# A change to a kernel

A Trainium2 kernel in raw Bass. Each change is traced through the code before it is run; then its result is given, and at the end why.

## The inputs

From the reference program:

~~~python
kernel_name = 'mk_cond_resid_d4_seqx_r2_4bebe5'
~~~

The reference program's inputs, by name, type and shape:

~~~text
x: float32 [32, 128, 2048]
cond_128: float32 [32, 128]
fside_S_0: float32 [128]
L0_cond_W0: float32 [128, 128]
L0_cond_b0: float32 [128]
L0_cond_W1: float32 [128, 128]
L0_cond_b1: float32 [128]
L0_cond_W2: float32 [128, 8]
L0_cond_b2: float32 [8]
L0_cond_weight: float32 [8, 128, 128, 1]
L0_cond_bias_k: float32 [8, 128]
L1_cond_weight: float32 [128, 32, 9]
L1_cond_c_weight: float32 [128, 128]
L2_cond_W0: float32 [128, 128]
L2_cond_b0: float32 [128]
L2_cond_W1: float32 [128, 128]
L2_cond_b1: float32 [128]
L2_cond_W2: float32 [128, 8]
L2_cond_b2: float32 [8]
L2_cond_weight: float32 [8, 128, 128, 1]
L2_cond_bias_k: float32 [8, 128]
L3_cond_W0: float32 [128, 128]
L3_cond_b0: float32 [128]
L3_cond_W1: float32 [128, 128]
L3_cond_b1: float32 [128]
L3_cond_W2: float32 [128, 8]
L3_cond_b2: float32 [8]
L3_cond_weight: float32 [8, 128, 128, 1]
L3_cond_bias_k: float32 [8, 128]
~~~

## The kernel

This version passes the check below. Parts that the changes do not touch are left out, as marked.

~~~python
from contextlib import ExitStack
import concourse.bass as bass
from concourse import mybir
F32 = mybir.dt.float32
F32R = mybir.dt.float32r
ALU = mybir.AluOpType
ACT = mybir.ActivationFunctionType
AX_X = mybir.AxisListType.X
P = 128
B = 32
L = 2048
K = 8
PH = 4
G = 4
CG = P // G
T = L // PH
TAPS = 9
SHIFTS = 3
NL = 3
OG = 16
NOG = P // OG
# ... lines 22 to 37 stand in the diff
        self.known = isinstance(i, int)
        self.u = BODY * i + r if self.known else None
    def has(self, lead):
        return not self.known or 0 <= self.u + lead < UNITS
    def is_first(self, lead, unit=0):
        return self.known and self.u + lead == unit
    def quarter(self, lead):
        return (self.r + lead) % PH
    def side(self, lead):
        return (self.r + lead) % 2
    def pair_side(self, lead):
        return (self.r + lead) // PH % 2
    def count(self, per, lead, extra=0):
        return self.i * (BODY * per) + (per * (self.r + lead) + extra)
    def uses(self, per, lead, extra=0):
        return self.i * (BODY // 2 * per) + (per * ((self.r + lead) // 2) + extra)
    def pairs(self, per, lead, extra=0):
        return self.i * (BODY // PH * per) + (per * ((self.r + lead) // PH) + extra)
# ... lines 56 to 61 stand in the diff
    with eng.Fori(LOOP_FROM // BODY, (LOOP_TO + 1) // BODY) as i:
        for r in range(BODY):
# ... lines 64 to 71 stand in the diff
        def sem(name):
            return ctx.enter_context(nc.semaphore(name))
        def two(name, shape, dt=F32):
            return [sb(f"{name}{j}", shape, dt) for j in range(2)]
        x_sb = two("x_sb", [P, PAIR, T])
        x_hi = two("x_hi", [P, PAIR, T], F32R)
        x_lo = two("x_lo", [P, PAIR, T], F32R)
        x1_chan = two("x1_chan", [P, PAIR, T])
        x1_poly = two("x1_poly", [P, G, PAIR, T])
        x1_hi = two("x1_hi", [P, PAIR, T + 2], F32R)
        x1_lo = two("x1_lo", [P, PAIR, T + 2], F32R)
        x2_poly = two("x2_poly", [P, PAIR, T])
        x2_chan = two("x2_chan", [P, PH, PAIR, T])
        x2_hi = two("x2_hi", [P, PAIR, T], F32R)
        x2_lo = two("x2_lo", [P, PAIR, T], F32R)
        y_sb = two("y_sb", [P, PAIR, T])
# ... lines 88 to 90 left out
        m_lo = two("m_lo", [P, PAIR, P], F32R)
        cur = two("cur", [P, COLS])
        a0_all = sb("a0_all", [P, B, P])
        m_all = sb("m_all", [P, B, P])
        conv_hi = sb("conv_hi", [P, G, SHIFTS, P], F32R)
        conv_lo = sb("conv_lo", [P, G, SHIFTS, P], F32R)
        c0_all = sb("c0_all", [P, B + PAIR])
        c2_all = sb("c2_all", [P, B])
# ... lines 99 to 121 stand in the diff
        lsub = sb("lsub", [B, NL, K])
        lexp = sb("lexp", [B, NL, K])
# ... lines 124 to 143 stand in the diff
            return ctx.enter_context(nc.psum_tensor(name, [P, PAIR, 512], F32))
        l0_ps = banks("l0_ps")
        cv_ps = banks("cv_ps")
# ... lines 147 to 153 stand in the diff
        remap1 = [sem(f"remap1_{j}") for j in range(2)]
# ... lines 155 to 161 stand in the diff
        mix_out = sem("mix_out")
        bias_out = sem("bias_out")
        m_made = sem("m_made")
        m_out = sem("m_out")
        e_out = sem("e_out")
        zero_cols = sem("zero_cols")
        zero_consts = sem("zero_consts")
        conv_split = sem("conv_split")
        cur_set = sem("cur_set")
        a0_split = sem("a0_split")
        m_split = sem("m_split")
        x_hi_done = sem("x_hi_done")
        x_lo_done = sem("x_lo_done")
        l0_done = sem("l0_done")
        x1_out = sem("x1_out")
        x1_hi_done = sem("x1_hi_done")
        x1_lo_done = sem("x1_lo_done")
        conv_done = sem("conv_done")
        x2_out = sem("x2_out")
        x2_hi_done = sem("x2_hi_done")
        x2_lo_done = sem("x2_lo_done")
# ... lines 183 to 188 stand in the diff
            def load(s):
                wait(sp, x_lo_done, s.count(1, X_LOAD, -1))
# ... lines 191 to 220 stand in the diff
                    for p in range(PH):
                        sp.dma_start(x2_chan[s.pair_side(CONV)][CG * g:CG * (g + 1), p],
                                     x2_poly[j][CG * p:CG * (p + 1)]).then_inc(remap2[j], DMA)
            run_steps(sp, step, FIRST + 1)
            for j in range(2):
# ... lines 226 to 296 stand in the diff
                    for n, (w, a) in enumerate(((a0_hi, x_hi), (a0_lo, x_hi), (a0_hi, x_lo))):
                        mm = pe.matmul(l0_ps[:, k, 0:T], w[m][:, k, :], a[j][:, k, :], start=(n == 0), stop=(n == 2))
                    mm.then_inc(l0_done, 1)
            def convolve(s):
                pe.wait_ge(x1_lo_done, s.count(1, CONV, 1))
# ... lines 302 to 307 stand in the diff
                    n = 0
                    for sh in range(SHIFTS):
                        for w, a in ((conv_hi, x1_hi), (conv_lo, x1_hi), (conv_hi, x1_lo)):
                            mm = pe.matmul(cv_ps[:, k, 0:T], w[:, g, sh, :], a[j][:, k, sh:sh + T],
                                           start=(n == 0), stop=(n == 3 * SHIFTS - 1))
                            n += 1
                    mm.then_inc(conv_done, 1)
            def output(s):
                pe.wait_ge(x2_lo_done, s.count(1, OUTPUT, 1))
                if s.quarter(OUTPUT) == 0:
                    pe.wait_ge(m_split, s.pairs(2, OUTPUT, 2))
                j, m = s.side(OUTPUT), s.pair_side(OUTPUT)
                for k in range(PAIR):
                    wait(pe, y_out, s.count(2, OUTPUT, k - 1))
                    for n, (w, a) in enumerate(((m_hi, x2_hi), (m_lo, x2_hi), (m_hi, x2_lo))):
                        mm = pe.matmul(y_ps[:, k, 0:T], w[m][:, k, :], a[j][:, k, :], start=(n == 0), stop=(n == 2))
                    mm.then_inc(y_done, 1)
            def step(s):
                if s.has(LAYER0):
                    layer0(s)
                if s.has(CONV):
# ... lines 329 to 352 stand in the diff
                    act.wait_ge(cur_set, s.pairs(3, 0, 3 * 3))
                if s.has(LAYER0):
                    j = s.side(LAYER0)
                    wait(act, remap1[j], s.uses(ROWS_DMA, LAYER0))
                    if s.quarter(LAYER0) == 0:
                        wait(act, x1_lo_done, s.count(1, LAYER0, -PH))
                    if s.is_first(LAYER0, PH):
                        act.wait_ge(conv_split, 2)
                        act.wait_ge(mix_made, NL * NOG)
                    for k in range(PAIR):
                        act.wait_ge(l0_done, s.count(2, LAYER0, k + 1))
                        col = C_C0 + PAIR * (((s.r % PH) + LAYER0) // PH - 1) + k
                        nc.scalar.activation(x1_chan[j][:, k, :], l0_ps[:, k, 0:T], ACT.Identity,
                                             bias=c[:, col:col + 1]).then_inc(x1_out, 1)
# ... lines 367 to 373 left out
                if s.has(CONV):
                    j = s.side(CONV)
                    wait(act, remap2[j], s.uses(ROWS_DMA, CONV))
                    if s.quarter(CONV) == 0:
                        wait(act, x2_lo_done, s.count(1, CONV, -PH))
                    if s.is_first(CONV):
                        act.wait_ge(m_made, B // PAIR)
                    for k in range(PAIR):
                        act.wait_ge(conv_done, s.count(2, CONV, k + 1))
                        col = C_D + G * k + s.quarter(CONV)
                        nc.scalar.activation(x2_poly[j][:, k, :], cv_ps[:, k, 0:T], ACT.Identity,
                                             bias=c[:, col:col + 1]).then_inc(x2_out, 1)
                if s.has(OUTPUT):
                    j = s.side(OUTPUT)
                    wait(act, stored[j], s.uses(DMA, OUTPUT))
                    for k in range(PAIR):
                        act.wait_ge(y_done, s.count(2, OUTPUT, k + 1))
# ... lines 391 to 409 stand in the diff
                to = cur[s.pair_side(0)]
                base = s.pairs(PAIR, 0)
                for table, col, ahead, width, per in ((c0_all, C_C0, PAIR, 2 * PAIR, 1), (d_all, C_D, 0, PAIR, G),
                                                      (e_all, C_E, -2 * PAIR, 2 * PAIR, 1)):
                    lo, hi = 0, width
                    if s.known:
                        lo, hi = max(0, -(base + ahead)), min(width, B - (base + ahead))
                    if lo >= hi:
                        nc.gpsimd.memset(to[:, col:col + 1], 0.0).then_inc(cur_set, 1)
                        continue
                    src = table[:, bass.ds(base + (ahead + lo), hi - lo)]
                    dst = to[:, col + per * lo:col + per * hi]
                    if per > 1:
# ... lines 423 to 428 stand in the diff
                if s.known and s.u + PH > LAST:
                    return
                if s.is_first(0):
                    pool.wait_ge(e_out, B // PAIR)
                if not s.known:
                    pool.wait_ge(x1_out, s.count(2, LAYER0, 0))
                    pool.wait_ge(x2_out, s.count(2, CONV, 0))
                    pool.wait_ge(y_out, s.count(2, OUTPUT, 0))
                else:
                    for done, lead in ((x1_out, LAYER0), (x2_out, CONV), (y_out, OUTPUT)):
                        wait(pool, done, 2 * min(s.u + lead, UNITS))
                set_cur(ahead)
            set_cur(Step(-1, 0))
            run_steps(pool, step, -BODY)
        @block.vector
        def _(dve):
# ... lines 445 to 492 stand in the diff
                wait(dve, l0_done, s.count(2, X_SPLIT, -2))
                nc.vector.tensor_copy(x_hi[j][:], x_sb[j][:]).then_inc(x_hi_done, 1)
                dve.wait_ge(x_hi_done, s.count(1, X_SPLIT, 1))
                nc.vector.tensor_tensor(x_lo[j][:], x_sb[j][:], x_hi[j][:].bitcast(F32),
                                        ALU.subtract).then_inc(x_lo_done, 1)
            def split_weights(s, lead, every, hi, lo, done, reader):
                m = s.pair_side(lead)
                src = every[:, bass.ds(s.pairs(PAIR, lead), PAIR), :]
                wait(dve, reader, s.count(2, lead, -2 * PH))
                nc.vector.tensor_scalar(hi[m][:], src, 1.0, None, ALU.mult).then_inc(done, 1)
                dve.wait_ge(done, s.pairs(2, lead, 1))
                nc.vector.tensor_tensor(lo[m][:], src, hi[m][:].bitcast(F32), ALU.subtract).then_inc(done, 1)
            def step(s):
                if s.has(X1_SPLIT):
# ... lines 507 to 512 left out
                    dve.wait_ge(x1_hi_done, s.count(1, X1_SPLIT, 1))
                    nc.vector.tensor_tensor(x1_lo[j][:, :, 1:T + 1], x1_poly[m][:, g],
                                            x1_hi[j][:, :, 1:T + 1].bitcast(F32), ALU.subtract).then_inc(x1_lo_done, 1)
# ... lines 516 to 520 left out
                if s.has(X2_SPLIT):
                    j, m, p = s.side(X2_SPLIT), s.pair_side(X2_SPLIT), s.quarter(X2_SPLIT)
                    if p == 0:
                        if s.is_first(X2_SPLIT):
                            dve.wait_ge(m_out, B // PAIR)
                        split_weights(s, X2_SPLIT, m_all, m_hi, m_lo, m_split, y_done)
                        for h in range(2):
                            dve.wait_ge(remap2[h], s.uses(ROWS_DMA, X2_SPLIT, 2 * ROWS_DMA))
                    dve.wait_ge(x2_hi_done, s.count(1, X2_SPLIT, 1))
# ... lines 530 to 597 stand in the diff
    from concourse.bass_utils import run_bass_kernel_spmd
    a = {n: np.asarray(v) for n, v in inputs.items()}
    layers = ("L0", "L2", "L3")
    def stack(name, axis):
        return np.stack([a[f"{n}_cond_{name}"] for n in layers], axis=axis)
    taps = a["L1_cond_weight"].reshape(G, CG, CG, TAPS)
    conv = np.zeros((PH, CG, G, SHIFTS, PH, CG), np.float32)
# ... lines 605 to 608 left out
                if 0 <= k < TAPS:
                    conv[q, :, :, s, p, :] = taps[:, :, :, k].transpose(2, 0, 1)
    def by_phase(m):
        m = m.reshape(m.shape[0], G, 1, CG)
        return np.broadcast_to(m, (m.shape[0], G, PH, CG)).reshape(m.shape[0], G, P)
    def by_columns(m):
        return m.reshape(K, NOG, OG, P).transpose(0, 2, 1, 3).reshape(K * OG, NOG, P)
# ... lines 616 to 631 stand in the diff
    for name in _INS:
        v = np.ascontiguousarray(laid[name])
        arrays[f"in_{name}_dram"] = v
        args.append(nc.dram_tensor(f"in_{name}_dram", v.shape, mybir.dt.from_np(v.dtype), kind="ExternalInput").ap())
    args.append(nc.dram_tensor("out_dram", (B, P, PH, T), F32, kind="ExternalOutput").ap())
    cond_resid_kernel(nc, *args)
    got = run_bass_kernel_spmd(nc, [arrays], core_ids=[0]).results[0]["out_dram"]
    return np.ascontiguousarray(got.transpose(0, 1, 3, 2)).reshape(B, P, L)
~~~

## The check

Each version is built for the chip and then run in the instruction-level simulator with its race detector on. The run must end, and the outputs must be finite and agree with the reference within bounds. A version can fail by a data race, a semaphore race, a deadlock, NaN or inf, wrong values, a read of memory that it has not written, or a refusal by the build. The simulator fills memory that was never written with NaN and refuses most reads of bytes that still belong to an earlier tile.

## Change 1, to the kernel above

~~~diff
--- before.py
+++ after.py
@@ -22,16 +22,16 @@
 DMA = 16
 PAIR = 2
 UNITS = B // PAIR * PH
-X_LOAD, X_SPLIT, LAYER0, X1_SPLIT, CONV, X2_SPLIT, OUTPUT, STORE = 7, 6, 5, 1, 0, -5, -6, -7
+X_LOAD, X_SPLIT, LAYER0, X1_SPLIT, CONV, X2_SPLIT, OUTPUT, STORE = 8, 7, 6, 1, 0, -5, -6, -7
 FIRST, LAST = -X_LOAD, UNITS - 1 - STORE
 BODY = 8
 LOOP_FROM, LOOP_TO = 2 * BODY, UNITS - BODY - 1
 C_C0, C_D, C_E = 0, 4, 12
 COLS = 16
-ERF_P = [-2.72614225801306e-10, 2.77068142495902e-08, -2.10102402082508e-06, -5.69250639462346e-05,
-         -7.34990630326855e-04, -2.95459980854025e-03, -1.60960333262415e-02]
-ERF_Q = [-1.45660718464996e-05, -2.13374055278905e-04, -1.68282697438203e-03, -7.37332916720468e-03,
-         -1.42647390514189e-02]
+N_COND, N_W0, N_B0, N_B1 = 0, B, B + NL * P, B + NL * P + NL
+N_W1 = N_B1 + NL
+N_W2 = N_W1 + NL * P
+NET_COLS = N_W2 + NL * K
 class Step:
     def __init__(self, i, r):
         self.i, self.r = i, r
@@ -56,6 +56,14 @@
 def wait(eng, semaphore, value):
     if not isinstance(value, int) or value > 0:
         eng.wait_ge(semaphore, value)
+def share(s, total, first, end):
+    if not s.known or not first <= s.u < end:
+        return range(0)
+    return range(total * (s.u - first) // (end - first), total * (s.u + 1 - first) // (end - first))
+def mixes_of(s):
+    return [NOG + n for n in share(s, (NL - 1) * NOG, -LAYER0, -LAYER0 // 2)]
+def pairs_of(s):
+    return share(s, B // PAIR, -LAYER0 // 2, 0)
 def run_steps(eng, body, first=FIRST):
     for u in range(first, LOOP_FROM):
         body(Step(u // BODY, u % BODY))
@@ -64,8 +72,7 @@
             body(Step(i, r))
     for u in range(LOOP_TO + 1, LAST + 1):
         body(Step(u // BODY, u % BODY))
-def cond_resid_kernel(nc, x, cond_t, w0, w1, w2, b0, b1, b2, mix, bias0, bias2, bias3, conv, c_weight,
-                      fside, eye, mask, out):
+def cond_resid_kernel(nc, x, net, rows, consts, mix, bias, conv, c_weight, out):
     with ExitStack() as ctx:
         def sb(name, shape, dt=F32):
             return ctx.enter_context(nc.sbuf_tensor(name, shape, dt))
@@ -99,23 +106,12 @@
         c3_all = sb("c3_all", [P, B])
         d_all = sb("d_all", [P, B, G])
         e_all = sb("e_all", [P, B])
-        eye_sb = sb("eye_sb", [P, P])
-        cond_sb = sb("cond_sb", [P, B])
-        w2_sb = sb("w2_sb", [P, NL, K])
-        b0_sb = sb("b0_sb", [P, NL])
-        b1_sb = sb("b1_sb", [P, NL])
-        b2_sb = sb("b2_sb", [1, NL * K])
-        mask_sb = sb("mask_sb", [P, OG])
-        bias0_sb = sb("bias0_sb", [K, P])
-        bias2_sb = sb("bias2_sb", [K, P])
-        bias3_sb = sb("bias3_sb", [K, P])
-        fside_sb = sb("fside_sb", [1, G, P])
+        consts_sb = sb("consts_sb", [P, P + OG])
+        eye_sb, mask_sb = consts_sb[:, 0:P], consts_sb[:, P:P + OG]
+        rows_sb = sb("rows_sb", [1, NL * K + G * P])
+        b2_row, fside_row = rows_sb[:, 0:NL * K], rows_sb[:, NL * K:].rearrange("p (g m) -> p g m", g=G)
+        bias_sb = sb("bias_sb", [K, NL, P])
         ones_sb = sb("ones_sb", [1, B])
-        pre = sb("pre", [P, NL, B])
-        arg = sb("arg", [P, NL, B])
-        sq = sb("sq", [P, NL, B])
-        num = sb("num", [P, NL, B])
-        den = sb("den", [P, NL, B])
         hid0 = sb("hid0", [P, NL, B])
         hid1 = sb("hid1", [P, NL, B])
         lmax = sb("lmax", [B, NL])
@@ -124,20 +120,31 @@
         lsum = sb("lsum", [B, NL])
         linv = sb("linv", [B, NL])
         att = sb("att", [B, NL, K, OG])
+        att_hi = sb("att_hi", [P, NL, B], F32R)
+        att_lo = sb("att_lo", [P, NL, B])
         att_t = sb("att_t", [K, NL, B])
         def part(buf, pattern, at, size):
             return buf[:].rearrange(pattern)[:, at:at + size]
         late = (x1_poly[1], "p g b t -> p (g b t)")
         conv_f = part(*late, 0, G * SHIFTS * P).rearrange("p (g s m) -> p g s m", g=G, s=SHIFTS)
         cw_sb = part(*late, 1536, G * P).rearrange("p (g m) -> p g m", g=G)
-        spread = part(*late, 2048, NL * B * OG).rearrange("p (n b o) -> p n b o", n=NL, b=B)
-        last = (y_sb[0], "p b t -> p (b t)")
-        mix0_sb = part(*last, 0, NOG * P).rearrange("p (g m) -> p g m", g=NOG)
-        last = (y_sb[1], "p b t -> p (b t)")
-        w0_sb = part(*last, 0, NL * P).rearrange("p (n m) -> p n m", n=NL)
-        w1_sb = part(*last, NL * P, NL * P).rearrange("p (n m) -> p n m", n=NL)
-        mix23_sb = [part(buf, "p b t -> p (b t)", 0, NOG * P).rearrange("p (g m) -> p g m", g=NOG)
-                    for buf in x2_poly]
+        def halves(hi, lo, at):
+            return [b[:, at:at + B * OG].rearrange("p (b o) -> p b o", b=B) for b in (hi, lo)]
+        flat = "p b t -> p (b t)"
+        spare = [buf[1][:].rearrange(flat) for buf in (x1_hi, x1_lo)]
+        after_a0 = [buf[0][:].rearrange(flat) for buf in (x1_hi, x1_lo)]
+        spread = [halves(*spare, 0), halves(*spare, B * OG), halves(*after_a0, 0)]
+        def by_og(buf):
+            return part(buf, flat, 0, NOG * P).rearrange("p (g m) -> p g m", g=NOG)
+        mix_f = [by_og(y_sb[0]), by_og(x2_poly[0]), by_og(x2_poly[1])]
+        mix_parts = [(by_og(x1_hi[0]), by_og(x1_lo[0])), (by_og(x2_hi[0]), by_og(x2_lo[0])),
+                     (by_og(x2_hi[1]), by_og(x2_lo[1]))]
+        net_sb = part(y_sb[1], flat, 0, NET_COLS)
+        cond_sb = net_sb[:, N_COND:N_COND + B]
+        w0_sb = net_sb[:, N_W0:N_W0 + NL * P].rearrange("p (n m) -> p n m", n=NL)
+        w1_sb = net_sb[:, N_W1:N_W1 + NL * P].rearrange("p (n m) -> p n m", n=NL)
+        w2_sb = net_sb[:, N_W2:N_W2 + NL * K].rearrange("p (n k) -> p n k", n=NL)
+        b0_sb, b1_sb = net_sb[:, N_B0:N_B0 + NL], net_sb[:, N_B1:N_B1 + NL]
         a23_all = [buf[:].rearrange("p q b t -> p (q b t)").rearrange("p (n m) -> p n m", n=B)
                    for buf in x2_chan]
         def banks(name):
@@ -147,7 +154,9 @@
         y_ps = banks("y_ps")
         mix_ps = banks("mix_ps")
         net_loaded = sem("net_loaded")
-        mix_loaded = sem("mix_loaded")
+        net2_loaded = sem("net2_loaded")
+        consts_loaded = sem("consts_loaded")
+        mix_loaded = [sem(f"mix_loaded{n}") for n in range(NL)]
         bias_loaded = sem("bias_loaded")
         conv_loaded = sem("conv_loaded")
         x_loaded = [sem(f"x_loaded{j}") for j in range(2)]
@@ -155,7 +164,16 @@
         remap2 = [sem(f"remap2_{j}") for j in range(2)]
         stored = [sem(f"stored{j}") for j in range(2)]
         ones_set = sem("ones_set")
-        setup_step = sem("setup_step")
+        chain = sem("chain")
+        pool_chain = sem("pool_chain")
+        gelus = sem("gelus")
+        logits_less_max = sem("logits_less_max")
+        att_ready = sem("att_ready")
+        att_split = sem("att_split")
+        att_t_ready = sem("att_t_ready")
+        spread_hi = [sem(f"spread_hi{n}") for n in range(NL)]
+        spread_lo = [sem(f"spread_lo{n}") for n in range(NL)]
+        mix_split = [sem(f"mix_split{n}") for n in range(NL)]
         setup_pe = sem("setup_pe")
         exp_done = sem("exp_done")
         mix_made = sem("mix_made")
@@ -183,6 +201,8 @@
         y_done = sem("y_done")
         y_out = sem("y_out")
         ROWS_DMA = 4 * DMA
+        prep_ps = [mix_ps[:, 0, :], mix_ps[:, 1, :], cv_ps[:, 0, :], cv_ps[:, 1, :]]
+        RING = len(prep_ps)
         block = ctx.enter_context(nc.Block())
         @block.sync
         def _(sp):
@@ -191,30 +211,30 @@
                 sp.dma_start(x_sb[s.side(X_LOAD)][:],
                              x[bass.ds(s.pairs(PAIR, X_LOAD), PAIR), :, s.quarter(X_LOAD), :].rearrange(
                                  "b c t -> c b t")).then_inc(x_loaded[s.side(X_LOAD)], DMA)
-            for dst, src in ((cond_sb[:], cond_t), (w0_sb, w0), (b0_sb[:], b0), (w1_sb, w1), (b1_sb[:], b1),
-                             (w2_sb[:], w2), (b2_sb[:], b2)):
-                sp.dma_start(dst, src).then_inc(net_loaded, DMA)
-            for dst, src in ((eye_sb[:], eye), (mask_sb[:], mask), (mix0_sb, mix[:, 0]), (mix23_sb[0], mix[:, 1]),
-                             (mix23_sb[1], mix[:, 2])):
-                sp.dma_start(dst, src).then_inc(mix_loaded, DMA)
-            load(Step(-1, 1))
-            for dst, src in ((bias0_sb[:], bias0), (bias2_sb[:], bias2), (bias3_sb[:], bias3), (cw_sb, c_weight),
-                             (fside_sb[:], fside)):
-                sp.dma_start(dst, src).then_inc(bias_loaded, DMA)
+            sp.dma_start(net_sb[:, :N_W1], net[:, :N_W1]).then_inc(net_loaded, DMA)
+            sp.dma_start(net_sb[:, N_W1:], net[:, N_W1:]).then_inc(net2_loaded, DMA)
+            sp.dma_start(rows_sb[:], rows).then_inc(net2_loaded, DMA)
+            sp.dma_start(consts_sb[:], consts).then_inc(consts_loaded, DMA)
+            sp.dma_start(mix_f[0], mix[:, 0]).then_inc(mix_loaded[0], DMA)
+            load(Step(-1, 0))
+            sp.dma_start(bias_sb[:], bias).then_inc(bias_loaded, DMA)
+            sp.dma_start(cw_sb, c_weight).then_inc(bias_loaded, DMA)
+            for n in range(1, NL):
+                sp.dma_start(mix_f[n], mix[:, n]).then_inc(mix_loaded[n], DMA)
             sp.dma_start(conv_f, conv).then_inc(conv_loaded, DMA)
             def step(s):
                 if s.has(X_LOAD):
                     load(s)
-                if s.has(STORE):
-                    wait(sp, y_out, s.count(2, STORE, 2))
-                    sp.dma_start(out[bass.ds(s.pairs(PAIR, STORE), PAIR), :, s.quarter(STORE), :].rearrange(
-                        "b c t -> c b t"), y_sb[s.side(STORE)][:]).then_inc(stored[s.side(STORE)], DMA)
                 if s.has(LAYER0):
                     q, j = s.quarter(LAYER0), s.side(LAYER0)
                     wait(sp, x1_out, s.count(2, LAYER0, 2))
                     for g in range(G):
                         sp.dma_start(x1_poly[s.pair_side(LAYER0)][CG * q:CG * (q + 1), g],
                                      x1_chan[j][CG * g:CG * (g + 1)]).then_inc(remap1[j], DMA)
+                if s.has(STORE):
+                    wait(sp, y_out, s.count(2, STORE, 2))
+                    sp.dma_start(out[bass.ds(s.pairs(PAIR, STORE), PAIR), :, s.quarter(STORE), :].rearrange(
+                        "b c t -> c b t"), y_sb[s.side(STORE)][:]).then_inc(stored[s.side(STORE)], DMA)
                 if s.has(CONV):
                     g, j = s.quarter(CONV), s.side(CONV)
                     wait(sp, x2_out, s.count(2, CONV, 2))
@@ -226,71 +246,81 @@
                 sp.wait_ge(stored[j], DMA * (UNITS // 2))
         @block.tensor
         def _(pe):
-            pe.wait_ge(net_loaded, 7 * DMA)
+            pe.wait_ge(net_loaded, DMA)
             for n in range(NL):
-                mm = pe.matmul(y_ps[:, 0, B * n:B * (n + 1)], w0_sb[:, n, :], cond_sb[:], start=True, stop=True)
-            mm.then_inc(setup_pe, 1)
-            pe.wait_ge(setup_step, HID0)
+                pe.matmul(y_ps[:, 0, B * n:B * (n + 1)], w0_sb[:, n, :], cond_sb, start=True,
+                          stop=True).then_inc(setup_pe, 1)
+            pe.wait_ge(net2_loaded, 2 * DMA)
             for n in range(NL):
-                mm = pe.matmul(y_ps[:, 1, B * n:B * (n + 1)], w1_sb[:, n, :], hid0[:, n, :], start=True, stop=True)
-            mm.then_inc(setup_pe, 1)
+                pe.wait_ge(gelus, n + 1)
+                pe.matmul(y_ps[:, 1, B * n:B * (n + 1)], w1_sb[:, n, :], hid0[:, n, :], start=True,
+                          stop=True).then_inc(setup_pe, 1)
             logits = y_ps[0:B, 0, 128:128 + NL * K]
             pe.wait_ge(ones_set, 1)
-            pe.matmul(logits, ones_sb[:], b2_sb[:], start=True, stop=False, skip_group_check=True)
-            pe.wait_ge(setup_step, HID1)
+            pe.matmul(logits, ones_sb[:], b2_row, start=True, stop=False, skip_group_check=True)
             for n in range(NL):
+                pe.wait_ge(gelus, NL + n + 1)
                 mm = pe.matmul(logits[:, K * n:K * (n + 1)], hid1[:, n, :], w2_sb[:, n, :], start=False, stop=True,
                                skip_group_check=True)
             mm.then_inc(setup_pe, 1)
-            pe.wait_ge(mix_loaded, 5 * DMA)
-            pe.wait_ge(setup_step, ATT)
+            pe.wait_ge(consts_loaded, DMA)
+            pe.wait_ge(att_ready, 1)
             for n in range(NL):
-                pe.matmul(cv_ps[:, 0, B * n:B * (n + 1)], att[:, n].rearrange("b k o -> b (k o)"), eye_sb[0:B, 0:B],
-                          start=True, stop=True)
+                mm = pe.matmul(l0_ps[:, 0, B * n:B * (n + 1)], att[:, n].rearrange("b k o -> b (k o)"),
+                               eye_sb[0:B, 0:B], start=True, stop=True)
+            mm.then_inc(setup_pe, 1)
             for n in range(NL):
-                mm = pe.matmul(cv_ps[0:K, 1, B * n:B * (n + 1)], att[:, n, :, 0], eye_sb[0:B, 0:B], start=True,
+                mm = pe.matmul(l0_ps[0:K, 1, B * n:B * (n + 1)], att[:, n, :, 0], eye_sb[0:B, 0:B], start=True,
                                stop=True)
             mm.then_inc(setup_pe, 1)
-            def mixture(layer):
-                pe.wait_ge(setup_step, SPREAD[layer])
-                w = mix0_sb if layer == 0 else mix23_sb[layer - 1]
-                for o in range(NOG):
-                    n = NOG * layer + o
-                    wait(pe, mix_out, n - 1)
-                    pe.matmul(mix_ps[:, n % 2, :], w[:, o, :], spread[:, layer].rearrange("p b o -> p (b o)"),
-                              start=True, stop=True).then_inc(mix_made, 1)
-            def pair_products(first, end):
-                pe.wait_ge(mix_out, NL * NOG)
-                pe.wait_ge(bias_out, 4)
-                for m in range(first, end):
-                    wait(pe, m_out, m - 1)
-                    wait(pe, e_out, m - 1)
-                    ps = mix_ps[:, m % 2, :]
-                    for k in range(PAIR):
-                        n = PAIR * m + k
-                        pe.matmul(ps[:, P * k:P * (k + 1)], a23_all[0][:, n, :], a23_all[1][:, n, :],
-                                  start=True, stop=True)
-                        mm = pe.matmul(ps[:, PAIR * P + k:PAIR * P + k + 1], a23_all[1][:, n, :], c2_all[:, n:n + 1],
-                                       start=True, stop=True)
-                    mm.then_inc(m_made, 1)
+            def mixture(n):
+                layer, o = n // NOG, n % NOG
+                if o == 0:
+                    pe.wait_ge(mix_split[layer], 2)
+                    pe.wait_ge(spread_hi[layer], 1)
+                    pe.wait_ge(spread_lo[layer], 1)
+                wait(pe, mix_out, n + 1 - RING)
+                (w_hi, w_lo), (a_hi, a_lo) = mix_parts[layer], spread[layer]
+                for k, (w, a) in enumerate(((w_hi, a_hi), (w_lo, a_hi), (w_hi, a_lo))):
+                    mm = pe.matmul(prep_ps[n % RING], w[:, o, :], a.rearrange("p b o -> p (b o)"), start=(k == 0),
+                                   stop=(k == 2))
+                mm.then_inc(mix_made, 1)
+            def pair_product(m):
+                if m == 0:
+                    pe.wait_ge(mix_out, NL * NOG)
+                    pe.wait_ge(bias_out, 4)
+                wait(pe, m_out, m + 1 - RING)
+                wait(pe, e_out, m + 1 - RING)
+                ps = prep_ps[m % RING]
+                for k in range(PAIR):
+                    n = PAIR * m + k
+                    pe.matmul(ps[:, P * k:P * (k + 1)], a23_all[0][:, n, :], a23_all[1][:, n, :],
+                              start=True, stop=True)
+                    mm = pe.matmul(ps[:, PAIR * P + k:PAIR * P + k + 1], a23_all[1][:, n, :], c2_all[:, n:n + 1],
+                                   start=True, stop=True)
+                mm.then_inc(m_made, 1)
             def biases():
-                pe.wait_ge(bias_loaded, 5 * DMA)
+                pe.wait_ge(bias_loaded, 2 * DMA)
                 for g in range(G):
-                    pe.matmul(y_ps[:, 1, 128 + B * g:128 + B * (g + 1)], cw_sb[:, g, :], cond_sb[:], start=True,
+                    pe.matmul(y_ps[:, 1, 128 + B * g:128 + B * (g + 1)], cw_sb[:, g, :], cond_sb, start=True,
                               stop=False)
-                    pe.matmul(y_ps[:, 1, 128 + B * g:128 + B * (g + 1)], fside_sb[:, g, :], ones_sb[:],
+                    pe.matmul(y_ps[:, 1, 128 + B * g:128 + B * (g + 1)], fside_row[:, g, :], ones_sb[:],
                               start=False, stop=True)
-                pe.wait_ge(setup_step, ATT_T)
-                for n, b in enumerate((bias0_sb, bias2_sb, bias3_sb)):
-                    mm = pe.matmul(y_ps[:, 0, 256 + B * n:256 + B * (n + 1)], b[:], att_t[:, n, :], start=True,
-                                   stop=True)
+                pe.wait_ge(att_t_ready, 1)
+                for n in range(NL):
+                    mm = pe.matmul(y_ps[:, 0, 256 + B * n:256 + B * (n + 1)], bias_sb[:, n, :], att_t[:, n, :],
+                                   start=True, stop=True)
                 mm.then_inc(setup_pe, 1)
-            mixture(0)
+            for n in range(NOG):
+                mixture(n)
             biases()
             def layer0(s):
                 pe.wait_ge(x_lo_done, s.count(1, LAYER0, 1))
                 if s.quarter(LAYER0) == 0:
                     pe.wait_ge(a0_split, s.pairs(2, LAYER0, 2))
+                if s.is_first(LAYER0):
+                    pe.wait_ge(att_split, 2)
+                    pe.wait_ge(att_t_ready, 1)
                 j, m = s.side(LAYER0), s.pair_side(LAYER0)
                 for k in range(PAIR):
                     wait(pe, x1_out, s.count(2, LAYER0, k - 1))
@@ -302,6 +332,8 @@
                 if s.is_first(CONV):
                     pe.wait_ge(conv_split, 2)
                     pe.wait_ge(zero_cols, 4)
+                    pe.wait_ge(m_out, B // PAIR)
+                    pe.wait_ge(e_out, B // PAIR)
                 j, g = s.side(CONV), s.quarter(CONV)
                 for k in range(PAIR):
                     wait(pe, x2_out, s.count(2, CONV, k - 1))
@@ -329,24 +361,23 @@
                     convolve(s)
                 if s.has(OUTPUT):
                     output(s)
-                if s.is_first(LAYER0, 0):
-                    mixture(1)
-                if s.is_first(LAYER0, 1):
-                    mixture(2)
-                if s.is_first(LAYER0, 2):
-                    pair_products(0, B // PAIR // 2)
-                if s.is_first(LAYER0, 3):
-                    pair_products(B // PAIR // 2, B // PAIR)
+                for n in mixes_of(s):
+                    mixture(n)
+                for m in pairs_of(s):
+                    pair_product(m)
             run_steps(pe, step)
         @block.scalar
         def _(act):
-            act.wait_ge(setup_step, LSUB)
+            for layer, (bias, to) in enumerate(((b0_sb, hid0), (b1_sb, hid1))):
+                act.wait_ge(setup_pe, NL * (layer + 1))
+                for n in range(NL):
+                    nc.scalar.activation(to[:, n, :], y_ps[:, layer, B * n:B * (n + 1)], ACT.Gelu,
+                                         bias=bias[:, n:n + 1]).then_inc(gelus, 1)
+            act.wait_ge(logits_less_max, 1)
             nc.scalar.activation(lexp[:], lsub[:], ACT.Exp).then_inc(exp_done, 1)
-            def m_evacuate(first, end):
-                for m in range(first, end):
-                    act.wait_ge(m_made, m + 1)
-                    nc.scalar.activation(m_all[:, PAIR * m:PAIR * (m + 1), :].rearrange("p n m -> p (n m)"),
-                                         mix_ps[:, m % 2, 0:PAIR * P], ACT.Identity).then_inc(m_out, 1)
+            for n in range(1, NL):
+                act.wait_ge(mix_loaded[n], DMA)
+                nc.scalar.activation(mix_parts[n][0], mix_f[n], ACT.Identity).then_inc(mix_split[n], 1)
             def step(s):
                 c = cur[s.pair_side(0)]
                 if s.r % PH == 0 or s.is_first(LAYER0):
@@ -391,19 +422,34 @@
                         col = C_E + PAIR * (((s.r % PH) + OUTPUT) // PH + 2) + k
                         nc.scalar.activation(y_sb[j][:, k, :], y_ps[:, k, 0:T], ACT.Identity,
                                              bias=c[:, col:col + 1]).then_inc(y_out, 1)
-                if s.is_first(LAYER0, 2):
-                    m_evacuate(0, B // PAIR // 2)
-                if s.is_first(LAYER0, 3):
-                    m_evacuate(B // PAIR // 2, B // PAIR)
+                for m in pairs_of(s):
+                    act.wait_ge(m_made, m + 1)
+                    nc.scalar.activation(m_all[:, PAIR * m:PAIR * (m + 1), :].rearrange("p n m -> p (n m)"),
+                                         prep_ps[m % RING][:, 0:PAIR * P], ACT.Identity).then_inc(m_out, 1)
             run_steps(act, step)
         @block.gpsimd
         def _(pool):
             nc.gpsimd.memset(ones_sb[:], 1.0).then_inc(ones_set, 1)
             for j in range(2):
-                for buf in (x1_hi[j], x1_lo[j]):
-                    nc.gpsimd.memset(buf[:, :, 0:T + 2:T + 1].bitcast(F32), 0.0).then_inc(zero_cols, 1)
                 nc.gpsimd.memset(cur[j][:], 0.0).then_inc(zero_consts, 1)
             nc.gpsimd.memset(c0_all[:, B:], 0.0).then_inc(zero_consts, 1)
+            def spread_part(layer, half):
+                src = (att_hi[:].bitcast(F32), att_lo[:])[half][:, layer, :]
+                nc.gpsimd.tensor_tensor(spread[layer][half], src.unsqueeze(2).to_broadcast([P, B, OG]),
+                                        mask_sb.unsqueeze(1).to_broadcast([P, B, OG]),
+                                        ALU.mult).then_inc((spread_hi, spread_lo)[half][layer], 1)
+            pool.wait_ge(consts_loaded, DMA)
+            pool.wait_ge(att_split, 2)
+            spread_part(0, 1)
+            for n in range(1, NL):
+                if n == NL - 1:
+                    pool.wait_ge(mix_made, NOG)
+                spread_part(n, 0)
+                spread_part(n, 1)
+                pool.wait_ge(mix_loaded[n], DMA)
+                pool.wait_ge(mix_split[n], 1)
+                nc.gpsimd.tensor_tensor(mix_parts[n][1], mix_f[n], mix_parts[n][0].bitcast(F32),
+                                        ALU.subtract).then_inc(mix_split[n], 1)
             pool.wait_ge(zero_consts, 3)
             pool.wait_ge(bias_out, 4)
             def set_cur(s):
@@ -423,6 +469,19 @@
                         dst = dst.rearrange("p (n g) -> p n g", g=per)
                     nc.gpsimd.tensor_copy(dst, src).then_inc(cur_set, 1)
             def step(s):
+                if s.is_first(X_SPLIT):
+                    pool.wait_ge(conv_loaded, DMA)
+                    nc.gpsimd.tensor_tensor(conv_f[:, :, 1, :], conv_f[:, :, 1, :],
+                                            eye_sb.unsqueeze(1).to_broadcast([P, G, P]), ALU.add).then_inc(pool_chain, 1)
+                    pool.wait_ge(pool_chain, 1)
+                    nc.gpsimd.tensor_copy(conv_hi[:], conv_f).then_inc(conv_split, 1)
+                    pool.wait_ge(conv_split, 1)
+                    nc.gpsimd.tensor_tensor(conv_lo[:], conv_f, conv_hi[:].bitcast(F32),
+                                            ALU.subtract).then_inc(conv_split, 1)
+                    pool.wait_ge(mix_made, NL * NOG)
+                    for j in range(2):
+                        for buf in (x1_hi[j], x1_lo[j]):
+                            nc.gpsimd.memset(buf[:, :, 0:T + 2:T + 1].bitcast(F32), 0.0).then_inc(zero_cols, 1)
                 if s.r % PH:
                     return
                 ahead = Step(s.i, s.r + PH) if not s.known else Step((s.u + PH) // BODY, (s.u + PH) % BODY)
@@ -445,48 +504,16 @@
             steps = [0]
             def after(ins):
                 steps[0] += 1
-                ins.then_inc(setup_step, 1)
-                dve.wait_ge(setup_step, steps[0])
-            def gelu(ps, bias, to):
-                for n in range(NL):
-                    steps[0] += 1
-                    nc.vector.tensor_scalar(pre[:, n, :], ps[:, B * n:B * (n + 1)], bias[:, n:n + 1], None,
-                                            ALU.add).then_inc(setup_step, 1)
-                dve.wait_ge(setup_step, steps[0])
-                after(nc.vector.tensor_scalar(arg[:], pre[:], 0.7071067811865476, 4.0, ALU.mult, ALU.min))
-                after(nc.vector.tensor_scalar(arg[:], arg[:], -4.0, None, ALU.max))
-                after(nc.vector.tensor_tensor(sq[:], arg[:], arg[:], ALU.mult))
-                after(nc.vector.tensor_scalar(num[:], sq[:], ERF_P[0], ERF_P[1], ALU.mult, ALU.add))
-                after(nc.vector.tensor_scalar(den[:], sq[:], ERF_Q[0], ERF_Q[1], ALU.mult, ALU.add))
-                after(nc.vector.tensor_tensor(num[:], num[:], sq[:], ALU.mult))
-                for c in ERF_P[2:-1]:
-                    after(nc.vector.scalar_tensor_tensor(out=num[:], in0=num[:], scalar=c, in1=sq[:], op0=ALU.add,
-                                                         op1=ALU.mult))
-                after(nc.vector.scalar_tensor_tensor(out=num[:], in0=num[:], scalar=ERF_P[-1], in1=arg[:],
-                                                     op0=ALU.add, op1=ALU.mult))
-                after(nc.vector.tensor_tensor(den[:], den[:], sq[:], ALU.mult))
-                for c in ERF_Q[2:-1]:
-                    after(nc.vector.scalar_tensor_tensor(out=den[:], in0=den[:], scalar=c, in1=sq[:], op0=ALU.add,
-                                                         op1=ALU.mult))
-                after(nc.vector.tensor_scalar(den[:], den[:], ERF_Q[-1], None, ALU.add))
-                after(nc.vector.reciprocal(den[:], den[:]))
-                after(nc.vector.tensor_tensor(num[:], num[:], den[:], ALU.mult))
-                after(nc.vector.tensor_scalar(num[:], num[:], 1.0, 0.5, ALU.add, ALU.mult))
-                after(nc.vector.tensor_tensor(to[:], num[:], pre[:], ALU.mult))
-            def spread_att(layer):
-                after(nc.vector.tensor_tensor(spread[:, layer],
-                                              cv_ps[:, 0, B * layer:B * (layer + 1)].unsqueeze(2).to_broadcast([P, B, OG]),
-                                              mask_sb[:].unsqueeze(1).to_broadcast([P, B, OG]), ALU.mult))
-                assert steps[0] == SPREAD[layer]
-            def mix_evacuate(layer):
+                ins.then_inc(chain, 1)
+                dve.wait_ge(chain, steps[0])
+            def mix_evacuate(n):
+                layer, o = n // NOG, n % NOG
                 to = a0_all if layer == 0 else a23_all[layer - 1]
-                for o in range(NOG):
-                    n = NOG * layer + o
-                    dve.wait_ge(mix_made, n + 1)
-                    nc.vector.tensor_tensor(to[:, :, OG * o:OG * (o + 1)],
-                                            mix_ps[:, n % 2, :].rearrange("p (b o) -> p b o", b=B),
-                                            eye_sb[:, OG * o:OG * (o + 1)].unsqueeze(1).to_broadcast([P, B, OG]),
-                                            ALU.add).then_inc(mix_out, 1)
+                dve.wait_ge(mix_made, n + 1)
+                nc.vector.tensor_tensor(to[:, :, OG * o:OG * (o + 1)],
+                                        prep_ps[n % RING].rearrange("p (b o) -> p b o", b=B),
+                                        eye_sb[:, OG * o:OG * (o + 1)].unsqueeze(1).to_broadcast([P, B, OG]),
+                                        ALU.add).then_inc(mix_out, 1)
             def split_x(s):
                 j = s.side(X_SPLIT)
                 dve.wait_ge(x_loaded[j], s.uses(DMA, X_SPLIT, DMA))
@@ -530,68 +557,51 @@
                     wait(dve, y_done, s.count(2, X2_SPLIT, -2))
                     nc.vector.tensor_tensor(x2_lo[j][:], x2_chan[m][:, p], x2_hi[j][:].bitcast(F32),
                                             ALU.subtract).then_inc(x2_lo_done, 1)
-                if s.is_first(LAYER0, 0):
-                    spread_att(1)
-                    mix_evacuate(1)
-                if s.is_first(LAYER0, 1):
-                    spread_att(2)
-                    mix_evacuate(2)
-                    dve.wait_ge(conv_loaded, DMA)
-                    for g in range(G):
-                        after(nc.vector.tensor_tensor(conv_f[:, g, 1, :], conv_f[:, g, 1, :], eye_sb[:], ALU.add))
-                    nc.vector.tensor_copy(conv_hi[:], conv_f).then_inc(conv_split, 1)
-                    dve.wait_ge(conv_split, 1)
-                    nc.vector.tensor_tensor(conv_lo[:], conv_f, conv_hi[:].bitcast(F32),
-                                            ALU.subtract).then_inc(conv_split, 1)
-                if s.is_first(LAYER0, 2) or s.is_first(LAYER0, 3):
-                    half = B // PAIR // 2
-                    first = half * s.quarter(LAYER0) - 2 * half
-                    for m in range(first, first + half):
-                        dve.wait_ge(m_out, m + 1)
-                        nc.vector.tensor_tensor(e_all[:, PAIR * m:PAIR * (m + 1)],
-                                                mix_ps[:, m % 2, PAIR * P:PAIR * (P + 1)],
-                                                c3_all[:, PAIR * m:PAIR * (m + 1)], ALU.add).then_inc(e_out, 1)
-            dve.wait_ge(net_loaded, 7 * DMA)
-            dve.wait_ge(setup_pe, 1)
-            gelu(y_ps[:, 0], b0_sb, hid0)
-            assert steps[0] == HID0
-            split_x(Step(-1, 2))
-            dve.wait_ge(setup_pe, 2)
-            gelu(y_ps[:, 1], b1_sb, hid1)
-            assert steps[0] == HID1
-            dve.wait_ge(setup_pe, 3)
+                for n in mixes_of(s):
+                    mix_evacuate(n)
+                for m in pairs_of(s):
+                    dve.wait_ge(m_out, m + 1)
+                    nc.vector.tensor_tensor(e_all[:, PAIR * m:PAIR * (m + 1)],
+                                            prep_ps[m % RING][:, PAIR * P:PAIR * (P + 1)],
+                                            c3_all[:, PAIR * m:PAIR * (m + 1)], ALU.add).then_inc(e_out, 1)
+            dve.wait_ge(mix_loaded[0], DMA)
+            nc.vector.tensor_copy(mix_parts[0][0], mix_f[0]).then_inc(mix_split[0], 1)
+            dve.wait_ge(mix_split[0], 1)
+            nc.vector.tensor_tensor(mix_parts[0][1], mix_f[0], mix_parts[0][0].bitcast(F32),
+                                    ALU.subtract).then_inc(mix_split[0], 1)
+            dve.wait_ge(setup_pe, 2 * NL + 1)
             logits = y_ps[0:B, 0, 128:128 + NL * K].rearrange("b (n k) -> b n k", n=NL)
             after(nc.vector.tensor_reduce(lmax[:], logits, AX_X, ALU.max))
-            after(nc.vector.tensor_tensor(lsub[:], logits, lmax[:].unsqueeze(2).to_broadcast([B, NL, K]), ALU.subtract))
-            assert steps[0] == LSUB
+            nc.vector.tensor_tensor(lsub[:], logits, lmax[:].unsqueeze(2).to_broadcast([B, NL, K]),
+                                    ALU.subtract).then_inc(logits_less_max, 1)
             dve.wait_ge(exp_done, 1)
             after(nc.vector.tensor_reduce(lsum[:], lexp[:], AX_X, ALU.add))
             after(nc.vector.reciprocal(linv[:], lsum[:]))
-            after(nc.vector.tensor_tensor(att[:], lexp[:].unsqueeze(3).to_broadcast([B, NL, K, OG]),
-                                          linv[:].unsqueeze(2).unsqueeze(3).to_broadcast([B, NL, K, OG]), ALU.mult))
-            assert steps[0] == ATT
-            dve.wait_ge(mix_loaded, 5 * DMA)
-            dve.wait_ge(setup_pe, 4)
-            spread_att(0)
-            after(nc.vector.tensor_copy(att_t[:], cv_ps[0:K, 1, 0:NL * B].rearrange("k (n b) -> k n b", n=NL)))
-            assert steps[0] == ATT_T
-            mix_evacuate(0)
-            dve.wait_ge(setup_pe, 5)
+            nc.vector.tensor_tensor(att[:], lexp[:].unsqueeze(3).to_broadcast([B, NL, K, OG]),
+                                    linv[:].unsqueeze(2).unsqueeze(3).to_broadcast([B, NL, K, OG]),
+                                    ALU.mult).then_inc(att_ready, 1)
+            dve.wait_ge(consts_loaded, DMA)
+            dve.wait_ge(setup_pe, 2 * NL + 2)
+            att_ps = l0_ps[:, 0, 0:NL * B].rearrange("p (n b) -> p n b", n=NL)
+            nc.vector.tensor_copy(att_hi[:], att_ps).then_inc(att_split, 1)
+            dve.wait_ge(att_split, 1)
+            nc.vector.tensor_tensor(att_lo[:], att_ps, att_hi[:].bitcast(F32), ALU.subtract).then_inc(att_split, 1)
+            nc.vector.tensor_tensor(spread[0][0], att_hi[:, 0, :].bitcast(F32).unsqueeze(2).to_broadcast([P, B, OG]),
+                                    mask_sb.unsqueeze(1).to_broadcast([P, B, OG]), ALU.mult).then_inc(spread_hi[0], 1)
+            dve.wait_ge(setup_pe, 2 * NL + 3)
+            nc.vector.tensor_copy(att_t[:], l0_ps[0:K, 1, 0:NL * B].rearrange("k (n b) -> k n b",
+                                                                              n=NL)).then_inc(att_t_ready, 1)
+            for n in range(NOG):
+                mix_evacuate(n)
+            split_x(Step(-1, BODY - X_SPLIT))
+            dve.wait_ge(setup_pe, 2 * NL + 4)
             for n, to in enumerate((c0_all, c2_all, c3_all)):
                 nc.vector.tensor_copy(to[:, 0:B], y_ps[:, 0, 256 + B * n:256 + B * (n + 1)]).then_inc(bias_out, 1)
             nc.vector.tensor_copy(d_all[:].rearrange("p n g -> p g n"),
                                   y_ps[:, 1, 128:128 + G * B].rearrange("p (g n) -> p g n", g=G)).then_inc(bias_out, 1)
             dve.wait_ge(mix_out, NOG)
             run_steps(dve, step, -X_SPLIT)
-GELU_STEPS = 3 + 3 + 2 + 1 + (len(ERF_P) - 3) + 1 + 1 + (len(ERF_Q) - 3) + 1 + 4
-HID0 = GELU_STEPS
-HID1 = HID0 + GELU_STEPS
-LSUB = HID1 + 2
-ATT = LSUB + 3
-ATT_T = ATT + 2
-SPREAD = [ATT + 1, ATT + 3, ATT + 4]
-_INS = ["x", "cond_t", "w0", "w1", "w2", "b0", "b1", "b2", "mix", "bias0", "bias2", "bias3", "conv", "c_weight",
-        "fside", "eye", "mask"]
+_INS = ["x", "net", "rows", "consts", "mix", "bias", "conv", "c_weight"]
 def kernel(**inputs):
     import numpy as np
     import concourse.bacc as bacc
@@ -616,16 +626,16 @@
     w = [a[f"{n}_cond_weight"][..., 0] for n in layers]
     laid = {
         "x": a["x"].reshape(B, P, T, PH).transpose(0, 1, 3, 2),
-        "cond_t": a["cond_128"].T,
-        "w0": stack("W0", 1), "w1": stack("W1", 1), "w2": stack("W2", 1),
-        "b0": stack("b0", 1), "b1": stack("b1", 1), "b2": stack("b2", 0).reshape(1, NL * K),
+        "net": np.concatenate([a["cond_128"].T, stack("W0", 1).reshape(P, NL * P), stack("b0", 1), stack("b1", 1),
+                               stack("W1", 1).reshape(P, NL * P), stack("W2", 1).reshape(P, NL * K)], axis=1),
+        "rows": np.concatenate([stack("b2", 0).reshape(1, NL * K), by_phase(a["fside_S_0"].reshape(1, P)).reshape(1, -1)],
+                               axis=1),
+        "consts": np.concatenate([np.eye(P, dtype=np.float32), np.tile(np.eye(OG, dtype=np.float32), (K, 1))],
+                                 axis=1),
         "mix": np.stack([by_columns(w[0]), by_columns(w[1].transpose(0, 2, 1)), by_columns(w[2])], axis=1),
-        "bias0": a["L0_cond_bias_k"], "bias2": a["L2_cond_bias_k"], "bias3": a["L3_cond_bias_k"],
+        "bias": stack("bias_k", 1),
         "conv": conv.reshape(P, G, SHIFTS, P),
         "c_weight": by_phase(a["L1_cond_c_weight"].T),
-        "fside": by_phase(a["fside_S_0"].reshape(1, P)),
-        "eye": np.eye(P, dtype=np.float32),
-        "mask": np.tile(np.eye(OG, dtype=np.float32), (K, 1)),
     }
     nc = bacc.Bacc("TRN2", target_bir_lowering=False, num_devices=1)
     arrays, args = {}, []
~~~

### Trace

1. The hunks, in order.
- Leads `X_LOAD, X_SPLIT, LAYER0` become 8, 7, 6; offsets for a packed `net` are added.
- `share`, `mixes_of`, `pairs_of` spread 16 mixtures and 16 pair products over steps.
- Inputs are packed; `consts_sb`, `rows_sb`, `bias_sb`, `att_hi`, `att_lo` are new.
- Aliases: `spread` and `mix_parts` in `x1_hi/lo`, `x2_hi/lo`; `mix_f` in `y_sb[0]`, `x2_poly`; `net_sb` in `y_sb[1]`.
- New semaphores replace `setup_step`; `prep_ps` is a ring of four banks (`mix_ps`, `cv_ps`).
- SP: new loads; the store moves behind `remap1`.
- PE: the attention transposes go to `l0_ps`; mixtures use three matmuls; new first-use waits.
- ACT: Gelu, and the hi parts of mixes 1 and 2.
- Pool: spreads, lo parts, conv split, later pad memsets.
- DVE: the polynomial gelu is removed; new prologue.
- Host: packing.

2. Layout. N_W0=32, N_B0=416, N_B1=419, N_W1=422, N_W2=806, NET_COLS=830, inside the 1024 elements of `y_sb[1]`. The concatenation order cond, W0, b0, b1, W1, W2 matches. `rows` is 24+512 wide; `bias` is [K, NL, P] in order L0, L2, L3. `net2_loaded` and `bias_loaded` each get two DMAs and are waited at 32.

3. `setup_pe` counts. W0 gives 1–3, W1 4–6, logits 7, att 8, att_t 9, biases 10. ACT waits 3 and 6; DVE waits 7, 8, 9, 10, each the right producer. ACT's reads of `b0_sb`, `b1_sb` follow `net_loaded` through PE's wait and `setup_pe`.

4. Do two engines meet in a `y_ps` bank? The Trainium skill ("PSUM — Partial Sum Buffer") states that two engines in one bank and quadrant collide even on disjoint columns. ACT reads bank 0 until `gelus` 3; the logits seed in bank 0 comes after `pe.wait_ge(gelus, n + 1)` with n=2. ACT reads bank 1 only after `setup_pe` 6, and `biases()` writes bank 1 after `gelus` 6. Its bank 0 writes follow `att_t_ready`, which descends from both logits reads through `logits_less_max`, `exp_done`, `att_ready`. The seed's `start=True` clears the bits, then sets them on its columns, so the three `start=False` matmuls add. The first `output` follows `pe.wait_ge(bias_out, 4)`.

5. `l0_ps`. DVE reads bank 0 after 8 while PE writes bank 1. The first `layer0` waits `att_split` 2 and `att_t_ready` 1, covering every read. `spread[0][0]` reads `att_hi` after `dve.wait_ge(att_split, 1)`.

6. The ring. `mixes_of`: u=-6 gives 8–12, u=-5 13–17, u=-4 18–23. `pairs_of`: u=-3 0–4, u=-2 5–9, u=-1 10–15. Mixture 4 reuses bank 0 after `mix_out` 1; mixture 23 waits 20, freeing mixture 19. Pair 0 waits `mix_out` 24; pair 15 waits `m_out` and `e_out` 12. DVE reads a bank after `m_out`, so never beside ACT. The first `convolve` now waits both at 16 before writing `cv_ps`.

7. Aliases in `x1_hi/lo`, 1028 elements flat. `spread[0]` and `spread[1]` fill 0–511 and 512–1023 of side 1. `spread[2]` overwrites side 0, which holds `mix_parts[0]`, behind `pool.wait_ge(mix_made, NOG)`. Each mixture layer waits `mix_split` 2, `spread_hi`, `spread_lo`. The pad memsets touch 0, 513, 514, 1027 after `mix_made` 24, and PE waits `zero_cols` 4. The first X1 split (u=-1) writes `1:T + 1`, disjoint from the pads; DVE has waited `mix_made` 24 at u=-4 and ACT at u=-2. The writer of `x1_hi` is left out, and either engine is covered.

8. Other aliases. `x2_poly` is first rewritten at u=0 after `act.wait_ge(m_made, B // PAIR)`, which follows PE's `mix_split` 2 waits, hence the ACT and Pool reads of `mix_f`. `x2_hi/lo` are rewritten from u=5, `y_sb` from u=6, both after those waits. `x1_poly[1]` receives unit 4 after `conv_split` 2; `cw_sb` was read before `bias_out` 4, which precedes `cur_set` 3.

9. Pool to Pool. The Trainium skill ("GPSIMD Engine Reference") says consecutive Pool instructions are no barrier. The conv chain waits `pool_chain` 1 and `conv_split` 1 between its three instructions; the removed DVE block's `conv_loaded` wait reappears. `mix_split[n]` goes ACT 1, Pool wait 1, Pool 2, so its increments are ordered. No Pool operand lies in PSUM: `att_hi`, `att_lo`, `mask_sb`, `eye_sb` are SBUF.

10. Can the prologue lock? ACT now starts at u=-8 and waits `cur_set` −6+9=3. That needs Pool past `mix_made` 8, `mix_split[n]` 1 (ACT, before its steps) and `bias_out` 4 (DVE, needing only the unit 0 load and `setup_pe` 10). At u=-8 Pool sets `cur[1]`, reaching 6, before it blocks at u=-7 on `mix_made` 24. PE reaches mixture 23 after `layer0` of unit 2, needing `x1_out` 4 from ACT's u=-5 and `x_lo_done` 3 from DVE's u=-5; neither depends on Pool's u=-7. ACT's `conv_split` wait at u=-2 is met before Pool's block. The chain runs through.

11. New lead, bias column. `((r % 4) + 6) // 4 - 1` is 0, 0, 1, 1. At u=-6 column 2 holds `c0_all[0]` (base −4, lo 2). At u=-4 column 0 holds `c0_all[0]`, unit 2. At u=18, base 8, column 2 holds `c0_all[12]`, unit 24, pair 6. At u=57, base 28, column 0 holds `c0_all[30]`, unit 63. The loop's last load is 55+8=63, below 64. `load(Step(-1, 0))` and `split_x(Step(-1, 1))` are both unit 0; the DVE lines that treat unit 0 in the step are left out.

12. New lead, steady state. At u=18 ACT's unit 24 waits `x1_lo_done` 20, the split of unit 19, which DVE does first in the same step 18. Does that split need ACT's step 18? The printed DVE block waits `x1_hi_done`; its incrementer is left out. The printed X2 block has no hi copy on DVE, while the omitted X1 lines sit directly before the wait; the printed lines show no cycle. The moved store waits `y_out` of ACT's step u−1 and is needed at u+1.

13. Values and operands. `att_hi` times a 0/1 mask is exact; the three products drop only lo×lo. Gelu is a listed activation with a tight fit. On float32r outputs from GpSimd and ScalarE compute instructions the Trainium skill does not say, so that stays open. SBUF and semaphore growth is small.

14. Weighing. No printed access is left unordered, no count disagrees, no cycle appears. The riskiest new access is `spread[2]` over `mix_parts[0]`, closed by `pool.wait_ge(mix_made, NOG)`; next is `cv_ps` reuse, closed by the `m_out`/`e_out` waits. Residual risks are a refusal of float32r on Pool or of Gelu, and the unseen X1 lines. The version is expected to pass.

Verdict before the run: it passes the check (chance of passing: 72 in 100).

### Result

The version passed the check.

## Why change 1 passed

A near version failed with a data race:

~~~text
PsumBankConflict: PSUM bank conflict (core 0): Activation READ(y_ps) and the earlier PE WRITE(y_ps) both use PSUM bank 4, partitions 0-31, and nothing orders them: the earlier instruction is PE instruction #3 and engine Activation is only synchronized with PE instructions through #1.
Prior Instruction I-658 :  PE Matmult out=[dt.float32@y_ps_set+64:[[1024, 128], [1, 32]]] in=[dt.float32@y_sb1_set:[[1024, 128], [1, 32]], dt.float32@y_sb1_set+288:[[1024, 128], [1, 128]]] start_tensor_calc=True stop_tensor_calc=True tile_size=(128, 128) tile_position=(0, 0)  update:S[setup_pe]++1
[cut]
~~~

From that version to this one:

~~~diff
--- before.py
+++ after.py
@@ -370,6 +370,6 @@
         def _(act):
             for layer, (bias, to) in enumerate(((b0_sb, hid0), (b1_sb, hid1))):
+                act.wait_ge(setup_pe, NL * (layer + 1))
                 for n in range(NL):
-                    act.wait_ge(setup_pe, NL * layer + n + 1)
                     nc.scalar.activation(to[:, n, :], y_ps[:, layer, B * n:B * (n + 1)], ACT.Gelu,
                                          bias=bias[:, n:n + 1]).then_inc(gelus, 1)
~~~

The most fragile place is the first Gelu. The change makes each W0 matmul increment `setup_pe`, and all three write columns 0–95 of one bank, `y_ps[:, 0, ...]`. The Trainium skill ("PSUM — Partial Sum Buffer") states the deciding rule: two engines in one bank and quadrant collide even on disjoint columns. The message applies the same rule.

`act.wait_ge(setup_pe, NL * (layer + 1))`, placed before the `n` loop, keeps it right. ACT waits for 3, then 6, so all three matmuls into a bank finish before the first read. In the other direction, the logits seed follows `pe.wait_ge(gelus, n + 1)` at n=2.

The near version waited `NL * layer + n + 1`, which is 1 for the first Gelu. That matches "only synchronized with PE instructions through #1". The write named is `y_ps_set+64` with weights at `y_sb1_set+288`, which is 32 + 2·128, the n=2 W0 matmul (#3). The reader's line is cut; it is likely the Gelu of columns 0–31. The columns differ, but the bank is the same.

Before the change, one increment after the last matmul and `dve.wait_ge(setup_pe, 1)` gave this protection. Behaviour on a chip: not run.

The trace in hindsight. One side remark is false: step 13 speaks of SBUF growth, but the SBUF tensors that the diff removes take 1606 fp32 elements per partition and those it adds take 1256, so SBUF use shrinks; the verdict did not rest on it. Steps 3 and 4 decided it: "ACT waits 3 and 6", tested against the bank rule. Step 14 ranked `spread[2]` over `mix_parts[0]` as riskiest, while the near version broke at the Gelu wait that those steps had closed. The result settles, for this check, the doubts of steps 13 and 14: the build took Gelu and the float32r outputs on Pool and ScalarE. It also shows no cycle through the X1 lines. Steps 7, 11 and 12 rested partly on left-out lines: the writer of `x1_hi`, DVE's handling of unit 0, and the incrementer of `x1_hi_done`.

To carry over. When a change gives each matmul its own increment and several of them write column slices of one PSUM bank and quadrant, check that another engine's first read waits for the last of them that does not itself wait for that read, not only for the one that wrote its own columns.
